# A change to a kernel

A Trainium2 kernel in raw Bass. Each change is traced through the code before it is run; then its result is given, and at the end why.

## The inputs

From the reference program:

~~~python
kernel_name = 'mk_decoder_preln_d2_seqx_r8_f08f6e'
~~~

The reference program's inputs, by name, type and shape:

~~~text
x: float32 [8, 128, 128]
ctx_768: float32 [8, 77, 96]
L0_attn_Wq: float32 [128, 1024]
L0_attn_Wkv: float32 [128, 2048]
L0_attn_Wo: float32 [1024, 128]
L0_attn_bo: float32 [128]
L0_attn_rel_emb: float32 [32, 16]
L0_xattn_Wq: float32 [128, 128]
L0_xattn_bq: float32 [128]
L0_xattn_Wk: float32 [96, 128]
L0_xattn_bk: float32 [128]
L0_xattn_Wv: float32 [96, 128]
L0_xattn_bv: float32 [128]
L0_xattn_Wo: float32 [128, 128]
L0_xattn_bo: float32 [128]
L0_ffn_gate_w: float32 [16, 128]
L0_ffn_expert_bias: float32 [16]
L0_ffn_w_gate: float32 [16, 128, 128]
L0_ffn_w_up: float32 [16, 128, 128]
L0_ffn_w_down: float32 [16, 128, 128]
L0_ffn_shared_gate_w: float32 [128, 128]
L0_ffn_shared_up_w: float32 [128, 128]
L0_ffn_shared_down_w: float32 [128, 128]
L1_attn_Wqkv: float32 [128, 384]
L1_attn_bqkv: float32 [384]
L1_attn_Wout: float32 [128, 128]
L1_attn_bout: float32 [128]
L1_attn_gamma: float32 [128]
L1_attn_beta: float32 [128]
L1_attn_W1: float32 [128, 512]
L1_attn_b1: float32 [512]
L1_attn_W2: float32 [512, 128]
L1_attn_b2: float32 [128]
L1_xattn_Wq: float32 [128, 128]
L1_xattn_bq: float32 [128]
L1_xattn_Wk: float32 [96, 128]
L1_xattn_bk: float32 [128]
L1_xattn_Wv: float32 [96, 128]
L1_xattn_bv: float32 [128]
L1_xattn_Wo: float32 [128, 128]
L1_xattn_bo: float32 [128]
L1_ffn_Wg: float32 [128, 8]
L1_ffn_W1: float32 [8, 128, 512]
L1_ffn_b1: float32 [8, 512]
L1_ffn_W2: float32 [8, 512, 128]
L1_ffn_b2: float32 [8, 128]
~~~

## The kernel

This version passes the check below. Parts that the changes do not touch are left out, as marked.

~~~python
from contextlib import ExitStack
import numpy as np
import concourse.bass as bass
from concourse import mybir
F32 = mybir.dt.float32
BF16 = mybir.dt.bfloat16
F32R = mybir.dt.float32r
ALU = mybir.AluOpType
ACT = mybir.ActivationFunctionType
AX = mybir.AxisListType.X
P = 128
B = 8
T = B * P
PAIRS = B // 2
PT2 = 2 * P
H = 16
DH0 = 64
DH = P // H
NKV = 77
CKV = 96
# ... lines 21 to 38 left out
def shape_constants():
# ... lines 40 to 42 left out
    for _, rows, h0, nh in BLOCKS:
        at = 0
# ... lines 45 to 61 left out
    earlier = (np.arange(P)[:, None] < np.arange(P)[None, :]).astype(np.float32)
# ... lines 63 to 66 left out
    at = 0
    for reps, stride in ((2, 2), (4, 4), (4, 8), (2, 16)):
        for _ in range(reps):
# ... lines 70 to 74 left out
def program(nc, a, out, scratch, spread0, kstack):
# ... lines 76 to 84 left out
    sb, _, gsem = tools(ctx, "")
    x_all = sb("x_all", [P, B, P])
    xn_all = sb("xn_all", [P, B, P])
    xnT_all = sb("xnT_all", [P, T])
# ... lines 89 to 97 left out
    cols = sb("cols", [P, 24])
    ctx_kT = [sb(f"ctx_kT{l}", [P, B, NKV]) for l in range(2)]
    vx = [sb(f"vx{l}", [NKV, B, H, VW]) for l in range(2)]
    wqx = [sb(f"wqx{l}", [P, P]) for l in range(2)]
    wox = [sb(f"wox{l}", [P, P]) for l in range(2)]
    wq_three = [sb(f"wq_three{l}", [P, 4, CKV]) for l in range(2)]
    pick = sb("pick", [CKV, E0, P], BF16)
    ident_bf = sb("ident_bf", [P, P], BF16)
    earlier = sb("earlier", [P, P], BF16)
# ... lines 107 to 128 left out
    HB = B // 2
    def norm_vector(dve, n):
        for h in range(2):
# ... lines 132 to 138 left out
            dve.tensor_scalar(var[:, half], mv[:, half, 1], LN_EPS, None, ALU.add).then_inc(mv_done, 1)
        for b in range(B):
            dve.wait_ge(rstd_done, 2 * n + b // HB + 1)
            dve.tensor_scalar(xn_all[:, b, :], x_all[:, b, :], mv[:, b, 0:1], rstd[:, b:b + 1],
                              ALU.subtract, ALU.mult).then_inc(normed, 1)
# ... lines 144 to 152 left out
    def norm_scalar(act, n, turned, half=None):
        for j in range(2) if half is None else (half,):
            act.wait_ge(turn_done, B * n + 4 * j + 4)
            act.activation(xnT_all[:, 512 * j:512 * j + 512], turned[j], ACT.Copy).then_inc(copied, 1)
# ... lines 157 to 179 left out
    def setup_and_bias(bias0, w0, ctx0):
        wq, wkv, wo = w0
        ctxT, wv = ctx0
        with ExitStack() as st:
# ... lines 184 to 215 left out
            def _(act):
                act.dma_start(ctxT[0:CKV, :], a["ctxT"]).then_inc(ld_ctx, 16)
                for l, tag in ((0, "L0_xattn_"), (1, "L1_xattn_")):
                    act.dma_start(wk[:, l, :], a[tag + "Wk"]).then_inc(ld_ctx, 16)
                    act.dma_start(wv[0:CKV, P * l:P * l + P], a[tag + "Wv"]).then_inc(ld_ctx, 16)
                act.dma_start(consts[:, :], a["consts"]).then_inc(ld_ctx, 16)
                act.dma_start(cols[:, :], a["cols"]).then_inc(ld_ctx, 16)
# ... lines 223 to 225 left out
                for l in range(2):
                    for j in range(2):
# ... lines 228 to 230 left out
                        act.activation(ctx_kT[l][:, 4 * j:4 * j + 4, :], p_k[2 * l + j][:, 0:4 * NKV], ACT.Identity,
                                       bias=cols[:, 3 * l + 1:3 * l + 2]).then_inc(k_out, 1)
# ... lines 233 to 244 left out
            def _(dve):
                for l in range(2):
                    dve.memset(vx[l][:, :, :, DH], 1.0).then_inc(ones_set, 1)
                dve.memset(ctxT[CKV:CKV + 1, :], 1.0).then_inc(ones_set, 1)
# ... lines 249 to 258 left out
    def attention0(bias0, w0, ctx0, setup_sems):
# ... lines 260 to 264 left out
        WIDE = NG * DH0
        TURN, VALUE, OUT = 3, 4, 5
        with ExitStack() as st:
# ... lines 268 to 292 left out
            ob = ps("pv", (P, 4, P))
# ... lines 294 to 302 left out
            def rest_loads(sp):
                sp.dma_start(wo[:, :, :], a["L0_attn_Wo"].rearrange("(c p) n -> p c n", p=P)).then_inc(ld_rest, 16)
                n = 1
                for l, tag in ((0, "L0_xattn_"), (1, "L1_xattn_")):
                    sp.dma_start(wqx[l][:, :], a[tag + "Wq"]).then_inc(ld_rest, 16)
                    sp.dma_start(wox[l][:, :], a[tag + "Wo"]).then_inc(ld_rest, 16)
                    sp.dma_start(wq_three[l][:, :, :].rearrange("p g m -> p (g m)"), a[f"wq_three{l}"]).then_inc(ld_rest, 16)
                    n += 1
                    sp.dma_start(wv[CKV:CKV + 1, P * l:P * l + P], a[tag + "bv"].rearrange("(o n) -> o n", o=1)).then_inc(
                        ld_rest, 16)
                    n += 3
                for k, name in enumerate(("L0_attn_bo", "L0_xattn_bo", "L1_attn_bout", "L1_attn_b2", "L1_attn_gamma",
# ... lines 315 to 318 left out
            def raw_part(what, hg):
                at = slice(WIDE * hg, WIDE * hg + WIDE)
                return (wq[:, at], wkv[:, at], wkv[:, H * DH0 + WIDE * hg:H * DH0 + WIDE * hg + WIDE])[what]
            def part(w, what, hg):
                return w[:, what, WIDE * hg:WIDE * hg + WIDE]
            @block.tensor
            def _(pe):
                def fill(f, what):
# ... lines 327 to 339 left out
                    hi, lo = part(w_hi, what, hg), part(w_lo, what, hg)
                    for j in range(2):
                        out = fb[k % 2][:, PT2 * j:PT2 * j + PT2]
                        if what < 2:
                            x = [k[:, PT2 * i:PT2 * i + PT2] for k in (x_hi, x_lo)]
# ... lines 345 to 348 left out
                        else:
                            x = [k[:, PT2 * i + P * j:PT2 * i + P * j + P] for k in (x_hi, x_lo)]
# ... lines 351 to 354 left out
                def context_values(c):
# ... lines 356 to 359 left out
                    for j in range(2):
                        b = 2 * c + j
                        mm = pe.matmul(fb[c % 2][0:NKV, PT2 * j:PT2 * j + PT2], ctxT[:, NKV * b:NKV * b + NKV],
# ... lines 363 to 366 left out
                for n in range(G + OUT + 1):
                    f, b = divmod(n, 2)
                    if n < G:
# ... lines 370 to 372 left out
                        for h in range(NG):
                            row = slice(DH0 * (h % 2), DH0 * (h % 2) + DH0)
                            at = slice(P * b, P * b + P)
                            mm = pe.matmul(score[h % 2][:, h // 2, :], qT[f % 2][row, h // 2, at],
                                           kT[f % 2][row, h // 2, at], start=True, stop=True)
# ... lines 378 to 398 left out
                    if 0 <= t < G:
# ... lines 400 to 403 left out
                        for h in range(NG):
                            mm = pe.matmul(ob[DH0 * (h % 2):DH0 * (h % 2) + DH0, h // 2, :],
# ... lines 406 to 427 left out
            def _(act):
# ... lines 429 to 448 left out
                def rows_high(i, pairs):
                    at = slice(PT2 * i, PT2 * (i + pairs))
                    act.activation(x_hi[:, at], xnT_all[:, at], ACT.Copy).then_inc(S["x_hi_out"], pairs)
# ... lines 452 to 454 left out
                for hg in range(2):
                    for what in range(3):
                        act.activation(part(w_hi, what, hg), raw_part(what, hg), ACT.Copy).then_inc(S["w_hi_out"], 1)
# ... lines 458 to 460 left out
                for n in range(G + OUT + 1):
# ... lines 462 to 476 left out
                    if n < G:
# ... lines 478 to 480 left out
                        for h in range(NG):
                            act.activation(p[n % 4][:, h, :], s[n % 2][:, h, :], ACT.Exp,
                                           bias=least[:, n % 4, h:h + 1]).then_inc(S["exp_done"], 1)
# ... lines 484 to 488 left out
            def _(dve):
                def rows_low(i, pairs):
                    at = slice(PT2 * i, PT2 * (i + pairs))
                    dve.wait_ge(S["x_hi_out"], i + pairs)
                    dve.tensor_tensor(x_lo[:, at], xnT_all[:, at], x_hi[:, at].bitcast(F32),
                                      ALU.subtract).then_inc(S["x_lo_out"], pairs)
                rows_low(0, 1)
                for hg in range(2):
                    for what in range(3):
                        dve.wait_ge(S["w_hi_out"], 3 * hg + what + 1)
                        dve.tensor_tensor(part(w_lo, what, hg), raw_part(what, hg),
                                          part(w_hi, what, hg).bitcast(F32), ALU.subtract).then_inc(S["w_lo_out"], 1)
                for n in range(G + OUT + 2):
                    t = n - OUT - 2
                    if 0 <= t < G and t % 8 == 7:
# ... lines 504 to 507 left out
                        dve.tensor_tensor(xp, yb[:, 2:4, :], xp, ALU.add).then_inc(S["x_out"], 1)
                    if n < G:
# ... lines 510 to 513 left out
                        for half in range(2):
                            own_heads = slice(half, NG, 2)
                            dve.tensor_tensor(s[n % 2][:, own_heads, :], score[half][:, 0:2, :],
                                              bias0[:, NG * hg + half:NG * hg + NG:2, :], ALU.add).then_inc(S["biased"], 1)
# ... lines 518 to 521 left out
                    if 0 <= t < G:
                        dve.wait_ge(S["exp_done"], NG * (t + 1))
                        dve.tensor_reduce(total[:, t % 4, :], p[t % 4][:, :, :], AX, ALU.add).then_inc(S["sum_done"], 1)
# ... lines 525 to 529 left out
                    if 0 <= t < G:
# ... lines 531 to 534 left out
                        dve.tensor_copy(oT[:, b, 2 * hg:2 * hg + 2, :], ob[:, 0:2, :]).then_inc(S["oT_out"], 1)
# ... lines 536 to 538 left out
            def _(sp):
# ... lines 540 to 545 left out
                def load_expert(e):
                    sp.dma_start(raw[e % 2][:, :], a["experts0"][e].rearrange("p k m -> p (k m)")).then_inc(
                        S[f"landed{e % 2}"], 16)
                def store_part(m, to, which, stored):
                    l, half = divmod(m, 2)
                    for g in range(4):
                        sp.dma_start(kstack[l, HB * half:HB * half + HB, 32 * to:32 * to + 32, g, :].rearrange(
# ... lines 553 to 572 left out
            def _(pool):
                def split_late(k):
                    hg, what = 2 + k // 3, k % 3
                    hi, lo, full = part(w_hi, what, hg), part(w_lo, what, hg), raw_part(what, hg)
                    pool.tensor_tensor(hi, full, free(one[:, :], [[0, WIDE]]), ALU.mult).then_inc(S["w_hi_late"], 1)
                    pool.wait_ge(S["w_hi_late"], k + 1)
                    pool.tensor_tensor(lo, full, hi.bitcast(F32), ALU.subtract).then_inc(S["w_lo_late"], 1)
                def split_keys(l):
# ... lines 581 to 585 left out
                    pool.tensor_tensor(k_lo[:, :], whole, k_hi[:, :].bitcast(F32), ALU.subtract).then_inc(S["k_split"], 1)
# ... lines 587 to 599 left out
                def split_expert(e):
                    hi, lo = (k[:, e, :, :].rearrange("p k m -> p (k m)") for k in (we_hi, we_lo))
                    pool.wait_ge(S[f"landed{e % 2}"], 16 * (e // 2 + 1))
                    pool.tensor_tensor(hi, raw[e % 2][:, :], free(one[:, :], [[0, 3 * P]]), ALU.mult).then_inc(we_split, 1)
                    pool.wait_ge(we_split, 2 * e + 1)
                    pool.tensor_tensor(lo, raw[e % 2][:, :], hi.bitcast(F32), ALU.subtract).then_inc(we_split, 1)
# ... lines 606 to 610 left out
                for n in range(G):
# ... lines 612 to 625 left out
                    if n == 4:
                        pool.wait_ge(ld_rest, 16 * REST_LOADS)
                        pool.tensor_tensor(x_all[:, :, :], x_all[:, :, :], free(bo_a0, [[0, B], [1, P]]),
                                           ALU.add).then_inc(S["bo_added"], 1)
        return mine
    def cross_attention(l, loads=None, past_sems=(), ahead=None):
        SC = float(DH) ** -0.5
        STEPS = 2 * B
        SLOTS = B + 2
        KEYS = 4
# ... lines 636 to 642 stand in the diff
            s = [sb(f"s{j}", [P, 2, HG, NKV]) for j in range(2)]
            p = [sb(f"p{j}", [P, 2, HG, NKV]) for j in range(2)]
            pT = [sb(f"pT{j}", [NKV, 2, HG * P]) for j in range(2)]
            m = [sb(f"m{j}", [P, 2, HG]) for j in range(2)]
            oS = [sb(f"oS{j}", [P, 4 * P]) for j in range(2)]
            r = sb("r", [P, H])
            o = [sb(f"o{j}", [P, P]) for j in range(2)]
            oT = [sb(f"oT{j}", [P, P]) for j in range(2)]
            sbk = [ps(f"score{j}", (P, 2, 512)) for j in range(2)]
            tb = ps("turn", (P, 2, 512))
            ob = ps("pv", (P, 4 * P))
            bk = ps("back", (P, 4 * P))
            back = bk[:, :].rearrange("p (h c) -> p h c", c=32)
            norms[0] += 1
            norm = norms[0]
            turned = [tb[:, j, :] for j in range(2)]
            SPARE = HG * NKV
# ... lines 660 to 675 stand in the diff
            if past_sems:
                nc.clear_and_free_semaphores(past_sems)
            block = st.enter_context(nc.Block())
            def batch_at(n, lag):
                b, odd = divmod(n - lag, 2)
# ... lines 681 to 710 stand in the diff
                    sp.wait_ge(S["scores_done"], since["scores_done"] + 2 * (b - KEYS) + 2)
                    keys(b)
            @block.tensor
            def _(pe):
# ... lines 715 to 723 stand in the diff
                first(0)
                first(1)
                norm_tensor(pe, norm, turned, half=1)
                for n in range(2 * SLOTS + 5):
# ... lines 728 to 743 stand in the diff
                        if n >= STEPS:
                            pe.wait_ge(S["shifted"], since["shifted"] + STEPS)
                        else:
                            pe.wait_ge(S[bank_read], since[bank_read] + n - 1)
                        if b >= 1:
                            pe.wait_ge(S["x_out"], since["x_out"] + b)
                        pe.matmul(sbk[n % 2][:, 0, SPARE:SPARE + P], oT[b % 2][:, :], wox[l][:, :], start=True,
                                  stop=True).then_inc(S["y_done"], 1)
                    if n < STEPS:
# ... lines 753 to 755 left out
                        if n % 2 == 0:
                            pe.wait_ge(S[f"ks_landed{b % KEYS}"], since[f"ks_landed{b % KEYS}"] + 16 * (b // KEYS + 1))
                        for u in range(2):
                            g = 2 * (n % 2) + u
                            mm = pe.matmul(sbk[n % 2][:, u, 0:HG * NKV], qs[:, g, P * b:P * b + P],
                                           ks[b % KEYS][:, g, :], start=True, stop=True)
                        mm.then_inc(S["scores_done"], 1)
                    k, odd = divmod(n - 6, 2)
                    if not odd and 0 <= k < SLOTS:
                        if k < B:
                            pe.wait_ge(S["normed"], since["normed"] + k + 1)
                            mm = pe.transpose(bk[:, 0:P], o[k % 2][:, :], ident)
                        else:
                            pe.wait_ge(S["oT_out"], since["oT_out"] + B)
                            pe.wait_ge(S["xT_out"], since["xT_out"] + k - 2)
                        if k >= 2:
                            pe.wait_ge(S["xn_done"], since["xn_done"] + k - 1)
                            mm = pe.transpose(bk[:, P:2 * P], xn_all[:, k - 2, :], ident)
                        mm.then_inc(S["slot_done"], 1)
                    k = n - 2
                    if 0 <= k < STEPS:
# ... lines 777 to 780 left out
                        for u in range(2):
                            hg = 2 * (k % 2) + u
                            for j in range(HG):
                                mm = pe.matmul(ob[32 * j:32 * j + VW, P * hg:P * hg + P], vx[l][:, b, HG * hg + j, :],
# ... lines 785 to 796 left out
                    if b is not None:
# ... lines 798 to 800 left out
                        if b >= 3:
                            pe.wait_ge(S["xT_out"], since["xT_out"] + b - 2)
                        for hg in range(4):
                            mm = pe.transpose(bk[:, P * hg:P * hg + P], oS[b % 2][:, P * hg:P * hg + P], ident)
                        mm.then_inc(S["back_done"], 1)
                    if ahead is not None and n >= STEPS + 2 and n % 2 == 0:
                        for b in range(0 if n == STEPS + 2 else n // 2 - 5, n // 2 - 4):
                            pe.wait_ge(S["xT_out"], since["xT_out"] + b + 1)
                            ahead.logits(pe, b, tb)
            @block.scalar
            def _(act):
                act.preload_act_table(ACT.Exp)
                def first_high(g):
                    act.wait_ge(S["first_done"], since["first_done"] + g + 1)
                    act.activation(qs[:, g, 0:PT2], first_bank(g), ACT.Identity,
                                   bias=cols[0:CKV, 16 + 4 * l + g:17 + 4 * l + g]).then_inc(S["first_hi"], 1)
                norm_scalar(act, norm, turned, half=0)
                first_high(0)
                first_high(1)
# ... lines 820 to 831 stand in the diff
                        if k < B:
                            if k >= 2:
                                act.wait_ge(S["y_done"], since["y_done"] + k - 1)
                            act.activation(oT[k % 2][:, :], bk[:, 0:P], ACT.Copy).then_inc(S["oT_out"], 1)
                        if k >= 2:
                            act.activation(xnT_all[:, P * (k - 2):P * (k - 1)], bk[:, P:2 * P],
                                           ACT.Copy).then_inc(S["xT_out"], 1)
                    if ahead is not None and n in (STEPS + 3, 2 * SLOTS + 4):
                        half = 0 if n == STEPS + 3 else 1
                        act.wait_ge(S["xT_out"], since["xT_out"] + HB * (half + 1))
                        ahead.high_half(act, half)
                    b = batch_at(n, 3)
                    if b is not None:
# ... lines 845 to 847 left out
                        act.activation(oS[b % 2][:, :], ob[:, :], ACT.Copy).then_inc(S["o_out"], 1)
# ... lines 849 to 857 left out
                            act.wait_ge(S["turn_done"], since["turn_done"] + n - 1)
                        act.activation(p[n % 2][:, :, :, :], s[n % 2][:, :, :, :], ACT.Exp,
                                       scale=SC).then_inc(S["exp_done"], 1)
            @block.vector
            def _(dve):
                norm_vector(dve, norm)
                def first_low(g):
                    low = slice(64, CKV)
                    dve.wait_ge(S["first_hi"], since["first_hi"] + g + 1)
                    dve.scalar_tensor_tensor(out=qs[low, g, 0:PT2], in0=first_bank(g)[low, :],
# ... lines 868 to 878 stand in the diff
                for n in range(2 * B + 8):
# ... lines 880 to 889 stand in the diff
                        if n >= 2:
                            dve.wait_ge(S["exp_done"], since["exp_done"] + n - 1)
                        if l == 0:
                            dve.tensor_scalar(s[n % 2][:, :, :, :], scores(n), CLAMP / SC, -CLAMP / SC, ALU.min,
                                              ALU.max).then_inc(S["scores_read"], 1)
                        else:
                            dve.tensor_reduce(m[n % 2][:, :, :], scores(n), AX, ALU.max).then_inc(S["max_done"], 1)
                    b = batch_at(n, 7)
                    if b is not None:
                        dve.wait_ge(S["y_done"], since["y_done"] + b + 1)
                        dve.wait_ge(S["with_bias"], since["with_bias"] + 1)
                        dve.tensor_tensor(x_all[:, b, :], sbk[n % 2][:, 0, SPARE:SPARE + P], x_all[:, b, :],
                                          ALU.add).then_inc(S["x_out"], 1)
# ... lines 903 to 906 left out
                    if n < STEPS:
# ... lines 908 to 911 left out
                        else:
                            dve.wait_ge(S["max_done"], since["max_done"] + n + 1)
                            dve.tensor_tensor(s[n % 2][:, :, :, :], scores(n), maxima,
                                              ALU.subtract).then_inc(S["shifted"], 1)
                    if b is not None:
# ... lines 917 to 919 left out
                        dve.tensor_scalar(var[:, b:b + 1], mv[:, b, 1:2], LN_EPS, None,
                                          ALU.add).then_inc(S["var_done"], 1)
                    b = batch_at(n, 5)
                    if b is not None:
# ... lines 924 to 926 left out
                        if b >= 2:
                            dve.wait_ge(S["slot_done"], since["slot_done"] + b - 1)
# ... lines 929 to 935 left out
            def _(pool):
                norm_gpsimd(pool, norm)
                pool.wait_ge(normed, B * (norm + 1))
                pool.tensor_tensor(x_all[:, :, :], x_all[:, :, :], free(bo, [[0, B], [1, P]]),
                                   ALU.add).then_inc(S["with_bias"], 1)
                if ahead is not None:
                    ahead.splits(pool)
                for n in range(2 * B + 8):
                    maxima = free(m[n % 2][:, 0, 0:1], [[HG, 2], [1, HG], [0, NKV]])
                    if l == 0 and n < STEPS:
                        pool.wait_ge(S["max_done"], since["max_done"] + n + 1)
                        pool.tensor_tensor(s[n % 2][:, :, :, :], s[n % 2][:, :, :, :], maxima,
                                           ALU.subtract).then_inc(S["shifted"], 1)
                    b = batch_at(n, 8)
                    if b is not None:
# ... lines 951 to 954 left out
                        pool.tensor_scalar(xn_all[:, b, :], x_all[:, b, :], mv[:, b, 0:1], rstd[:, b:b + 1],
                                           ALU.subtract, ALU.mult).then_inc(S["xn_done"], 1)
# ... lines 957 to 965 left out
    with ctx:
        with ExitStack() as early:
            sb0, _, _ = tools(early, "w0_")
            bias0 = sb0("bias", [P, H, P])
            w0 = (sb0("wq", [P, H * DH0]), sb0("wkv", [P, 2 * H * DH0]), sb0("wo", [P, 8, P]))
            ctx0 = (sb0("ctxT", [CKV + 1, B * NKV]), sb0("wv", [CKV + 1, 2 * P]))
# ... lines 972 to 974 left out
        mixture0(nc, tools, spread0, x_all, xnT_all, consts, tables, we_hi, we_lo, we_split)
        attention1(nc, a, tools, layer_norm, x_all, xn_all, xnT_all, consts, rows, cols, eps_pow, pick)
        mixture1(nc, a, tools, cross_attention, x_all, xn_all, xnT_all, consts, tables)
        store()
def split_weights(dve, comb, experts, parts, rest, split, before=0):
    left, n = comb, before
    for k in range(3):
        part = parts[:, :, 32 * k:32 * k + experts]
        dve.tensor_copy(part, left).then_inc(split, 1)
        n += 1
        dve.wait_ge(split, n)
        if k < 2:
            dve.tensor_tensor(rest[:, :, 0:experts], left, part, ALU.subtract).then_inc(split, 1)
# ... lines 988 to 990 left out
def mixture0(nc, tools, spread, x_all, xnT_all, consts, tables, w_hi, w_lo, w_split):
    ident = consts[:, 0:P]
    _, _, _, _, gate_w, ebias, _, _, _, routing = tables
    HALF = T // 2
    HB = B // 2
# ... lines 996 to 1002 left out
    with ExitStack() as st:
        sb, ps, sem = tools(st, "e0_")
        x_hi, x_lo = (sb(n, [P, T], F32R) for n in ("x_hi", "x_lo"))
# ... lines 1006 to 1009 left out
        wT = sb("wT", [E0, T])
# ... lines 1011 to 1019 left out
        names = ("scored", "step", "combined", "spread_out", "gate_done", "up_done", "gated", "weighted", "made",
                 "hi_done", "lo_done", "y_done", "yT_out", "turn_done", "added") + tuple(f"c_landed{j}" for j in range(NC))
        S = {n: sem(n) for n in names} | routing
# ... lines 1023 to 1026 left out
        def _(sp):
            for half in range(2):
                part = slice(HALF * half, HALF * half + HALF)
                sp.wait_ge(S["wT_ready"], half + 1)
                sp.dma_start(spread[:, part], wT[:, part]).then_inc(S["spread_out"], 16)
                sp.wait_ge(S["spread_out"], 16 * (half + 1))
                for u in range(N):
# ... lines 1034 to 1039 left out
                    sp.dma_start(c[k % NC][:, :], spread[e:e + 1, part].to_broadcast([P, HALF])).then_inc(
                        S[f"c_landed{k % NC}"], 16)
        @block.tensor
        def _(pe):
# ... lines 1044 to 1078 left out
            for b in range(B):
                mm = pe.matmul(logits[:, b, :], xnT_all[:, P * b:P * b + P], gate_w[:, :], start=True, stop=True)
# ... lines 1081 to 1095 left out
        def _(act):
# ... lines 1097 to 1101 left out
            def combine_out(half):
                part = slice(HALF * half, HALF * half + HALF)
                act.wait_ge(S["wT_turned"], half + 1)
                act.activation(wT[:, part], rb[0:E0, :], ACT.Copy).then_inc(S["wT_ready"], 1)
# ... lines 1106 to 1110 left out
            for half in range(2):
                part = slice(HALF * half, HALF * half + HALF)
                act.activation(x_hi[:, part], xnT_all[:, part], ACT.Copy).then_inc(S["x_hi_done"], 1)
# ... lines 1114 to 1139 left out
        def _(dve):
            for half in range(2):
                part = slice(HALF * half, HALF * half + HALF)
                dve.wait_ge(S["x_hi_done"], half + 1)
                dve.tensor_tensor(x_lo[:, part], xnT_all[:, part], x_hi[:, part].bitcast(F32),
                                  ALU.subtract).then_inc(S["x_lo_done"], 1)
# ... lines 1146 to 1151 left out
            def route(half):
                mine = range(HB * half, HB * half + HB)
                at = slice(HB * half, HB * half + HB)
                own_values(dve.tensor_tensor(sel[:, at, :], scores[:, at, :], free(ebias[:, :], [[0, HB], [1, E0]]), ALU.add))
                own_values(*[dve.max(best[:, b, :], sel[:, b, :]) for b in mine])
                own_values(*[dve.match_replace(left[:, b, :], best[:, b, :], sel[:, b, :], LOWEST) for b in mine])
                own_values(dve.tensor_tensor(mask[:, at, :], left[:, at, :], sel[:, at, :], ALU.not_equal))
                own_values(dve.tensor_tensor(mask[:, at, :], mask[:, at, :], scores[:, at, :], ALU.mult))
                own_values(dve.tensor_reduce(total[:, at], mask[:, at, :], AX, ALU.add))
                own_values(dve.reciprocal(inv[:, at], total[:, at]))
                dve.scalar_tensor_tensor(out=comb[:, at, :], in0=mask[:, at, :], scalar=ROUTE_SCALE,
# ... lines 1163 to 1175 left out
            def low_part(u):
# ... lines 1177 to 1179 left out
                dve.tensor_tensor(h_lo[u % 2][:, :], h[u % 2][:, :], h_hi[u % 2][:, :].bitcast(F32),
                                  ALU.subtract).then_inc(S["lo_done"], 1)
            def add_out(half):
                dve.wait_ge(S["turn_done"], half + 1)
                xp = x_all[:, HB * half:HB * half + HB, :]
                dve.tensor_tensor(xp, rb[:, :].rearrange("p (b d) -> p b d", d=P), xp, ALU.add).then_inc(S["added"], 1)
# ... lines 1186 to 1195 left out
def attention1(nc, a, tools, layer_norm, x_all, xn_all, xnT_all, consts, rows, cols, eps_pow, pick):
# ... lines 1197 to 1202 left out
    SPLIT = 512
# ... lines 1204 to 1213 left out
    HB = B // 2
# ... lines 1215 to 1219 left out
    with ExitStack() as top:
        sb, _, top_sem = tools(top, "a1_")
# ... lines 1222 to 1228 left out
        qs = [sb(f"qs{j}", [P, P]) for j in range(2)]
# ... lines 1230 to 1256 left out
        with ExitStack() as st:
# ... lines 1258 to 1261 left out
            ob = [k[:, 0:H * (DH + 1)].rearrange("p (h d) -> p h d", h=H) for k in pv]
# ... lines 1263 to 1280 left out
            def _(pe):
# ... lines 1282 to 1298 left out
                def body(i, first, steps):
                    last = isinstance(i, int) and i == PAIRS
                    for n in steps:
# ... lines 1302 to 1314 left out
                        if here(first, last, k):
# ... lines 1316 to 1321 left out
                            for j, (col, n_rows, _, _) in enumerate(GBLOCKS[g]):
                                at = col - SPLIT * g
# ... lines 1324 to 1369 left out
            def _(act):
                act.preload_act_table(ACT.Exp)
                for h in range(2):
                    for k, j in enumerate((1, 0)):
                        act.wait_ge(S["qk_done"], 2 * h + k + 1)
                        act.activation((q, kk)[j][:, HT * h:HT * h + HT], sbk[2 * h + j][:, :], ACT.Identity,
                                       bias=cols[:, 6 + j:7 + j]).then_inc(S["qk_out"], 1)
# ... lines 1377 to 1382 left out
                act.activation(qs[0][:, :], q[:, 0:P], ACT.Copy).then_inc(S["q_ready"], 1)
# ... lines 1384 to 1410 left out
                for h in range(2):
                    act.wait_ge(S["oT_done"], HB * (h + 1))
                    act.activation(oT[:, HT * h:HT * h + HT], sbk[h][:, :], ACT.Identity,
                                   bias=cols[:, 8:9]).then_inc(S["oT_out"], 1)
                for h in range(2):
# ... lines 1416 to 1418 left out
                    for f in range(NF):
                        act.wait_ge(S["up_done"], NF * h + f + 1)
                        act.activation(rl[:, f, HT * h:HT * h + HT], sbk[f][:, :], ACT.Relu,
                                       bias=cols[:, 9 + f:10 + f]).then_inc(S["relu_done"], 1)
            @block.gpsimd
            def _(pool):
                for half in range(2):
                    pool.wait_ge(S["qk_out"], 2 * half + 1)
                    with pool.Fori(HB * half, HB * half + HB, 1) as b:
                        for h0, nh, stride, col in CLASSES:
                            keys = P // stride
# ... lines 1430 to 1440 left out
            def _(dve):
                dve.memset(q[:, T:T + P], 0.0).then_inc(S["vm_set"], 1)
# ... lines 1443 to 1445 left out
                for h in range(2):
                    dve.wait_ge(S["v_done"], h + 1)
                    for r0, r1, h0, h1 in ((0, P, 0, 10), (0, 64, 10, 14), (64, 80, 14, 16)):
                        src = tb[h][r0:r1, :, DH * h0:DH * h1].rearrange("p b (h d) -> p b h d", d=DH)
# ... lines 1450 to 1452 left out
                def body(i, first, steps):
                    last = isinstance(i, int) and i == PAIRS
                    for n in steps:
                        if not last:
# ... lines 1457 to 1459 left out
                            for h0, nh, stride, col in GROUPS[g]:
                                keys, c0 = P // stride, col - SPLIT * g
# ... lines 1462 to 1466 left out
                            for k, (h0, nh, stride, col) in enumerate(GROUPS[g]):
                                keys, c0 = P // stride, col - SPLIT * g
                                dve.wait_ge(S["max_done"], NSH * i + before + k + 1)
                                dve.tensor_tensor(free(s[n][:, c0:c0 + nh * keys], [[keys, nh], [1, keys]]),
                                                  free(sbk[n][:, c0:c0 + nh * keys], [[keys, nh], [1, keys]]),
                                                  free(m[:, b, h0:h0 + nh], [[1, nh], [0, keys]]),
                                                  ALU.subtract).then_inc(S["shifted"], 1)
                        b, g = divmod(n - NORM, 2)
                        if g == 1 and here(first, last, b):
                            dve.wait_ge(S["pv_done"], NGP * i + 2 * b + 2)
                            dve.reciprocal(r[:, b % 2, :], ob[b % 2][:, :, DH]).then_inc(S["recip_done"], 1)
# ... lines 1478 to 1490 left out
                def norm(k, h, dst, add, done):
# ... lines 1492 to 1494 left out
                    dve.tensor_scalar(var[:, HB * h:HB * h + HB], mv[:, HB * h:HB * h + HB, 1], LN_EPS, None,
                                      ALU.add).then_inc(S["var_ready"], 1)
# ... lines 1497 to 1499 left out
                    for b in of_half:
                        dve.scalar_tensor_tensor(out=dst[:, b, :], in0=y[:, b, :], scalar=rstd[:, b:b + 1], in1=add(b),
                                                 op0=ALU.mult, op1=ALU.add).then_inc(done, 1)
# ... lines 1503 to 1517 left out
def mixture1(nc, a, tools, cross_attention, x_all, xn_all, xnT_all, consts, tables):
    ident = consts[:, 0:P]
    rank = consts[:, 2 * P + 2 * H:2 * P + 2 * H + E1]
    pick, ident_bf, earlier, ones, _, _, wg, b2, x_done, routing = tables
    NF = FF // P
    with ExitStack() as top:
        sb, _, top_sem = tools(top, "m1_")
# ... lines 1525 to 1537 left out
        landed = [top_sem(f"landed{j}") for j in range(2)]
        b1_landed = [top_sem(f"b1_landed{j}") for j in range(2)]
        def load(sp, j, e):
            sp.dma_start(w1[j][:, :], a["L1_ffn_W1"][bass.ds(e, 1), :, :].rearrange(
                "o p m -> (o p) m")).then_inc(landed[j], 16)
            sp.dma_start(w2[j][:, :, :], a["L1_ffn_W2"][bass.ds(e, 1), :, :].rearrange(
                "o (f p) d -> (o p) f d", p=P)).then_inc(landed[j], 16)
# ... lines 1545 to 1551 left out
        HALF = T // 2
# ... lines 1553 to 1555 left out
        def split(pool, hi, lo, full, done, count):
            pool.tensor_tensor(hi, full, free(one[:, :], [[0, FF]]), ALU.mult).then_inc(done, 1)
            pool.wait_ge(done, 2 * count + 1)
            pool.tensor_tensor(lo, full, hi.bitcast(F32), ALU.subtract).then_inc(done, 1)
# ... lines 1560 to 1563 left out
        class Ahead:
            def splits(self, pool):
                pool.memset(one[:, :], 1.0).then_inc(one_ready, 1)
                pool.wait_ge(one_ready, 1)
                for j in range(2):
                    pool.wait_ge(landed[j], 32)
# ... lines 1570 to 1579 left out
            def high_half(self, act, half):
                part = slice(HALF * half, HALF * half + HALF)
                act.activation(x_hi[:, part], xnT_all[:, part], ACT.Copy).then_inc(routing["x_hi_done"], 1)
            def low_half(self, dve, half):
                part = slice(HALF * half, HALF * half + HALF)
                dve.wait_ge(routing["x_hi_done"], half + 3)
                dve.tensor_tensor(x_lo[:, part], xnT_all[:, part], x_hi[:, part].bitcast(F32),
                                  ALU.subtract).then_inc(routing["x_lo_done"], 1)
        ahead = Ahead()
        cross_attention(1, loads, ahead=ahead)
        with ExitStack() as st:
# ... lines 1591 to 1619 left out
            def _(pe):
# ... lines 1621 to 1624 left out
                def hidden(u, k, j, lot, first=False):
                    half = k % 2
                    part = slice(HALF * half, HALF * half + HALF)
                    if half == 0:
                        pe.wait_ge(S["w1_split"], 2 * (2 * lot + j + 1))
                    for f in range(NF):
                        if not first or k >= 1:
                            pe.wait_ge(S["gelu_done"], NF * (u - 1) + f + 1)
                        product(hb[f][:, :], w1_hi[j][:, P * f:P * f + P], w1_lo[j][:, P * f:P * f + P],
                                x_hi[:, part], x_lo[:, part]).then_inc(S["h_done"], 1)
# ... lines 1635 to 1699 left out
            def _(act):
                def gelus(u, k, j, lot, first=False):
# ... lines 1702 to 1708 left out
                    for f in range(NF + 1):
                        if f < NF:
                            act.wait_ge(S["h_done"], NF * u + f + 1)
                            act.activation(h[half][f], hb[f][:, :], ACT.Gelu,
                                           bias=b1[j][:, f:f + 1]).then_inc(S["gelu_done"], 1)
# ... lines 1714 to 1839 left out
def kernel(**inputs):
# ... lines 1841 to 1853 left out
    for l, n in enumerate(("L0_xattn_bq", "L1_xattn_bq")):
        three[4 * l:4 * l + 4, 0:CKV] = np.tile(g[n].reshape(4, 1, 32), (1, 3, 1)).reshape(4, CKV)
    arrays["cols"] = np.ascontiguousarray(np.concatenate(
        [np.stack([g[n] for n in names]), g["L1_attn_bqkv"].reshape(3, P), g["L1_attn_b1"].reshape(4, P), pad, three]).T)
    for l in range(2):
        wq = g[f"L{l}_xattn_Wq"].reshape(P, 4, 1, 32)
        arrays[f"wq_three{l}"] = np.ascontiguousarray(np.tile(wq, (1, 1, 3, 1)).reshape(P, 4 * CKV))
# ... lines 1861 to 1871 left out
~~~

## The check

Each version is built for the chip and then run in the instruction-level simulator with its race detector on. The run must end, and the outputs must be finite and agree with the reference within bounds. A version can fail by a data race, a semaphore race, a deadlock, NaN or inf, wrong values, a read of memory that it has not written, or a refusal by the build. The simulator fills memory that was never written with NaN and refuses most reads of bytes that still belong to an earlier tile.

## Change 1, to the kernel above

~~~diff
--- before.py
+++ after.py
@@ -636,7 +636,7 @@
         bo = (bo_x0, bo_x1)[l]
         with ExitStack() as st:
             sb, ps, sem = tools(st, f"x{l}_")
-            LATER = T - PT2
+            LATER = T - 2 * PT2
             q_hi, q_lo = (sb(n, [P, LATER], F32R) for n in ("q_hi", "q_lo"))
             qs = sb("qs", [CKV, 4, T], F32R)
             ks = [sb(f"ks{j}", [CKV, 4, HG * NKV], F32R) for j in range(KEYS)]
@@ -660,16 +660,15 @@
             names = ("q_done", "q_out", "scores_done", "scores_read", "max_done", "shifted", "exp_done", "turn_done",
                      "turned_out", "pv_done", "o_out", "back_done", "recip_done", "normed", "slot_done", "oT_out",
                      "y_done", "with_bias", "x_out", "stats_done", "aggr_done", "var_done", "rstd_done", "xn_done",
-                     "xT_out", "pv_zeroed", "q_hi_out", "q_lo_out", "first_done", "first_hi", "first_lo") + tuple(
-                         f"qs_landed{j}" for j in range(2)) + tuple(f"ks_landed{j}" for j in range(KEYS))
+                     "xT_out", "pv_zeroed", "q_hi_out", "q_lo_out", "first_done", "first_hi", "first_lo",
+                     "second_done", "second_hi", "second_lo", "qs_landed") + tuple(f"ks_landed{j}" for j in range(KEYS))
             if not xsem:
                 xsem.update({n: gsem("x_" + n) for n in names})
             S = xsem
-            one_layer = {"q_done": 2, "q_hi_out": 2, "q_lo_out": 2, "with_bias": 1, "pv_zeroed": 1, "slot_done": SLOTS}
+            one_layer = {"q_done": 1, "q_hi_out": 1, "q_lo_out": 1, "qs_landed": 16 * 12, "with_bias": 1, "pv_zeroed": 1, "slot_done": SLOTS}
             one_layer |= {n: STEPS for n in ("scores_done", "scores_read", "max_done", "shifted", "exp_done",
                                              "turn_done", "turned_out", "pv_done")}
-            one_layer |= {n: 4 for n in ("first_done", "first_hi", "first_lo")}
-            one_layer |= {f"qs_landed{j}": 16 * 12 for j in range(2)}
+            one_layer |= {n: 4 for n in ("first_done", "first_hi", "first_lo", "second_done", "second_hi", "second_lo")}
             one_layer |= {f"ks_landed{j}": 16 * (B // KEYS) for j in range(KEYS)}
             since = {n: l * one_layer.get(n, B) for n in names}
             bank_read = "scores_read" if l == 0 else "shifted"
@@ -681,30 +680,21 @@
                 return b if not odd and 0 <= b < B else None
             def scores(n):
                 return sbk[n % 2][:, :, 0:HG * NKV].rearrange("p u (h k) -> p u h k", h=HG)
-            def later_part(j):
-                at = slice(0, PT2) if j == 0 else slice(PT2, LATER)
-                return at, slice(at.start + PT2, at.stop + PT2)
             def first_bank(g):
                 return sbk[g // 2][0:CKV, g % 2, 0:PT2]
-            def later_bank(j):
-                return bk[:, 0:PT2] if j == 0 else ob[:, :]
+            def second_bank(g):
+                return bk[0:CKV, PT2 * (g % 2):PT2 * (g % 2) + PT2]
             @block.sync
             def _(sp):
                 def keys(b):
                     sp.dma_start(ks[b % KEYS][:, :, :].bitcast(F32), kstack[l, b]).then_inc(S[f"ks_landed{b % KEYS}"], 16)
-                keys(0)
-                keys(1)
-                for j in range(2):
-                    at, to = later_part(j)
-                    landed = S[f"qs_landed{j}"]
-                    for part, (src, out) in enumerate(((q_hi, "q_hi_out"), (q_hi, "q_hi_out"), (q_lo, "q_lo_out"))):
-                        sp.wait_ge(S[out], since[out] + j + 1)
-                        for g in range(4):
-                            sp.dma_start(qs[32 * part:32 * part + 32, g, to].bitcast(F32),
-                                         src[32 * g:32 * g + 32, at].bitcast(F32)).then_inc(landed, 16)
-                    if j == 0:
-                        for b in range(2, KEYS):
-                            keys(b)
+                for b in range(KEYS):
+                    keys(b)
+                for part, (src, out) in enumerate(((q_hi, "q_hi_out"), (q_hi, "q_hi_out"), (q_lo, "q_lo_out"))):
+                    sp.wait_ge(S[out], since[out] + 1)
+                    for g in range(4):
+                        sp.dma_start(qs[32 * part:32 * part + 32, g, 2 * PT2:T].bitcast(F32),
+                                     src[32 * g:32 * g + 32, :].bitcast(F32)).then_inc(S["qs_landed"], 16)
                 if loads is not None:
                     loads(sp)
                 for b in range(KEYS, B):
@@ -715,9 +705,12 @@
                 def first(g):
                     pe.matmul(first_bank(g), wq_three[l][:, g, :], xnT_all[:, 0:PT2], start=True,
                               stop=True).then_inc(S["first_done"], 1)
-                def later(j):
-                    _, to = later_part(j)
-                    pe.matmul(later_bank(j), wqx[l][:, :], xnT_all[:, to], start=True,
+                def second(g):
+                    mm = pe.matmul(second_bank(g), wq_three[l][:, g, :], xnT_all[:, PT2:2 * PT2], start=True, stop=True)
+                    if g % 2 == 1:
+                        mm.then_inc(S["second_done"], 2)
+                def later():
+                    pe.matmul(ob[:, :], wqx[l][:, :], xnT_all[:, 2 * PT2:T], start=True,
                               stop=True).then_inc(S["q_done"], 1)
                 norm_tensor(pe, norm, turned, half=0)
                 pe.wait_ge(copied, 2 * norm + 1)
@@ -728,16 +721,21 @@
                     if n == 1:
                         first(2)
                         first(3)
-                        later(0)
                         pe.wait_ge(copied, 2 * norm + 2)
-                        later(1)
+                        later()
+                        second(0)
+                        second(1)
                     if n == 2:
+                        pe.wait_ge(S["second_lo"], since["second_lo"] + 2)
+                        second(2)
+                        second(3)
                         pe.wait_ge(S["pv_zeroed"], since["pv_zeroed"] + 1)
                     if n < 2:
                         pe.wait_ge(S["first_lo"], since["first_lo"] + 2 * n + 2)
-                    if n in (4, 8):
-                        landed = f"qs_landed{n // 4 - 1}"
-                        pe.wait_ge(S[landed], since[landed] + 16 * 12)
+                    if n == 4:
+                        pe.wait_ge(S["second_lo"], since["second_lo"] + 4)
+                    if n == 8:
+                        pe.wait_ge(S["qs_landed"], since["qs_landed"] + 16 * 12)
                     b = batch_at(n, 7)
                     if b is not None:
                         pe.wait_ge(S["oT_out"], since["oT_out"] + b + 1)
@@ -820,12 +818,17 @@
                 norm_scalar(act, norm, turned, half=1)
                 first_high(2)
                 first_high(3)
-                for j in range(2):
-                    at, _ = later_part(j)
-                    act.wait_ge(S["q_done"], since["q_done"] + j + 1)
-                    act.activation(q_hi[:, at], later_bank(j), ACT.Identity,
-                                   bias=cols[:, 3 * l:3 * l + 1]).then_inc(S["q_hi_out"], 1)
+                act.wait_ge(S["q_done"], since["q_done"] + 1)
+                act.activation(q_hi[:, :], ob[:, :], ACT.Identity,
+                               bias=cols[:, 3 * l:3 * l + 1]).then_inc(S["q_hi_out"], 1)
+                def second_high(g):
+                    act.wait_ge(S["second_done"], since["second_done"] + 2 * (g // 2) + 2)
+                    act.activation(qs[:, g, PT2:2 * PT2], second_bank(g), ACT.Identity,
+                                   bias=cols[0:CKV, 16 + 4 * l + g:17 + 4 * l + g]).then_inc(S["second_hi"], 1)
                 for n in range(2 * SLOTS + 5):
+                    if 1 <= n <= 2:
+                        second_high(2 * n - 2)
+                        second_high(2 * n - 1)
                     k, odd = divmod(n - 6, 2)
                     if not odd and 0 <= k < SLOTS:
                         act.wait_ge(S["slot_done"], since["slot_done"] + k + 1)
@@ -868,11 +871,17 @@
                                              scalar=cols[low, 16 + 4 * l + g:17 + 4 * l + g],
                                              in1=qs[low, g, 0:PT2].bitcast(F32), op0=ALU.add,
                                              op1=ALU.subtract).then_inc(S["first_lo"], 1)
-                def later_low(j):
-                    at, _ = later_part(j)
-                    dve.wait_ge(S["q_hi_out"], since["q_hi_out"] + j + 1)
-                    dve.scalar_tensor_tensor(out=q_lo[:, at], in0=later_bank(j), scalar=cols[:, 3 * l:3 * l + 1],
-                                             in1=q_hi[:, at].bitcast(F32), op0=ALU.add,
+                def second_low(g):
+                    low = slice(64, CKV)
+                    dve.wait_ge(S["second_hi"], since["second_hi"] + g + 1)
+                    dve.scalar_tensor_tensor(out=qs[low, g, PT2:2 * PT2], in0=second_bank(g)[low, :],
+                                             scalar=cols[low, 16 + 4 * l + g:17 + 4 * l + g],
+                                             in1=qs[low, g, PT2:2 * PT2].bitcast(F32), op0=ALU.add,
+                                             op1=ALU.subtract).then_inc(S["second_lo"], 1)
+                def later_low():
+                    dve.wait_ge(S["q_hi_out"], since["q_hi_out"] + 1)
+                    dve.scalar_tensor_tensor(out=q_lo[:, :], in0=ob[:, :], scalar=cols[:, 3 * l:3 * l + 1],
+                                             in1=q_hi[:, :].bitcast(F32), op0=ALU.add,
                                              op1=ALU.subtract).then_inc(S["q_lo_out"], 1)
                 first_low(0)
                 first_low(1)
@@ -880,10 +889,12 @@
                     if n == 1:
                         first_low(2)
                         first_low(3)
-                        for j in range(2):
-                            later_low(j)
-                        dve.wait_ge(S["q_lo_out"], since["q_lo_out"] + 2)
+                        later_low()
+                        dve.wait_ge(S["q_lo_out"], since["q_lo_out"] + 1)
                         dve.memset(ob[:, :], 0.0).then_inc(S["pv_zeroed"], 1)
+                    if 1 <= n <= 2:
+                        second_low(2 * n - 2)
+                        second_low(2 * n - 1)
                     maxima = free(m[n % 2][:, 0, 0:1], [[HG, 2], [1, HG], [0, NKV]])
                     if n < STEPS:
                         dve.wait_ge(S["scores_done"], since["scores_done"] + n + 1)
~~~

### Trace

1. The diff, hunk by hunk.
   - `LATER = T - 2 * PT2` goes from 768 to 512, so `q_hi` and `q_lo` become [128, 512].
   - Names: `second_done`, `second_hi`, `second_lo` and one `qs_landed` replace `qs_landed0/1`. The per-layer counts become `q_done`, `q_hi_out`, `q_lo_out` 1, `qs_landed` 192 and the three `second_*` 4.
   - `later_part` and `later_bank` go. `second_bank(g)` is columns 0:256 or 256:512 of `bk`, rows 0:96.
   - SP: four `keys`, then 12 DMAs into `qs[..., 512:1024]`.
   - PE: `second(g)` into `bk` at n=1 and n=2, one `later()` into `ob`, new waits at n=2, 4 and 8.
   - ACT: one `q_hi` copy from `ob`, then `second_high` at n=1 and n=2.
   - DVE: one `later_low`, then `second_low` at n=1 and n=2.

2. Shapes. T=1024 and PT2=256. `later()` writes `ob[:, :]`, 512 fp32 or 2 KiB, one bank, from `xnT_all[:, 512:1024]`. Each DMA moves [32, 512] to [32, 512]. `second` writes [96, 256] from a [128, 96] stationary and a [128, 256] moving operand. The columns of `qs` split into 0:256 (first), 256:512 (second) and 512:1024 (DMA), which covers T with no overlap. SBUF use falls: `q_hi` and `q_lo` each lose 1 KiB per partition.

3. Counts over one layer. `second` increments by 2 at g=1 and g=3: total 4. `second_high` and `second_low` add 1 for each g: total 4. `qs_landed` gets 3 × 4 × 16 = 192, and PE waits for `since + 16 * 12`, the full total. No partial count of `qs_landed` is used, so increments of several DMAs cannot satisfy it early. Layer 1 starts from `since` = 4, 1 and 192, which agree. The list gains two semaphores net; whether they fit cannot be summed, since allocations elsewhere are left out.

4. Are the `qs` columns written before the score matmuls read them? Scores use `qs[:, g, P * b:P * b + P]`, b = n//2. For n=0..3 this is columns 0:256, guarded by `first_lo`. For n=4..7 it is 256:512, and PE waits `second_lo` + 4 at n=4. Each `second_low(g)` waited for `second_hi` g+1, so both writers are behind that wait. For n=8..15 it is 512:1024, and PE waits 192 at n=8. The last trip, n=15, reads 896:1024. Closed by the waits at n=4 and n=8.

5. Can the new waits close a cycle?
   - PE at n=1 issues `first(2)`, `first(3)`, `later()`, `second(0)`, `second(1)`, then waits `first_lo` 4. ACT serves `first_high(2)`, `first_high(3)` and `q_hi` before its loop.
   - ACT n=0 runs exp(0), whose shifted scores come from DVE n=0 (and Pool when l is 0). ACT n=1 then needs `second_done` 2, already issued by PE.
   - DVE n=1 runs `first_low(2)`, `first_low(3)`, `later_low`, the memset, then `second_low(0)` and `second_low(1)`, fed by ACT n=1.
   - PE n=2 waits `second_lo` 2, issues `second(2)` and `second(3)`, and raises `second_done` to 4. ACT n=2 and DVE n=2 follow.
   ACT's exp(1) needs the scores of n=1, which PE issues without DVE n=2. No printed dependence turns back.

6. `ob`: PE's `later()`, then ACT waits `q_done`, DVE waits `q_hi_out`, and DVE waits for its own `q_lo_out` before `memset(ob)`. PE waits `pv_zeroed` at n=2 before the first PV at k=0. Every hand-over has a wait.

7. `bk` against PE. ACT waits for `second_done` 2 before g=0 as well as g=1, so it does not read while `second(1)` writes. `second(2)` waits for `second_lo` 2, behind the reads of ACT and DVE of the first pair. The two `start=True` matmuls of a pair share a bank, and the Trainium skill's PSUM page says that a first matmul clears bits, not data; neither accumulates, so `second(0)`'s values stay. The lag of the back transposes is left out. Its guard `xT_out + b - 2` beside slot k = b - 1 fits lag 4, so b=0 would fall at n=4, after `second_lo` 4.

8. `bk` between ACT and DVE. ACT issues, back to back:
   `second_high(2 * n - 2)`
   `second_high(2 * n - 1)`
   The first raises `second_hi` to 1. DVE's `second_low(0)` waits only for `since + g + 1` = 1. From then DVE may read `second_bank(0)[64:96]` = `bk[64:96, 0:256]`, while ACT reads `second_bank(1)` = `bk[0:96, 256:512]`. Does anything hold either back? ACT's `second_high(1)` waits `second_done` 2, already met, and not `second_lo`. DVE does not wait `second_hi` 2. So nothing orders them. n=2 repeats it with g=2 and g=3; there DVE can be waiting at the top of its loop when `second_hi` reaches 3.

9. Do those reads meet in one bank and quadrant? `bk` is [128, 512] fp32, 2 KiB per partition, one bank; both halves lie in it. The partitions in common are 64 to 95, one quadrant. The PSUM page of the Trainium skill states that a ScalarE read with a VectorE read of one bank and quadrant collides, disjoint columns included, and that the chip does not arbitrate. The bytes are disjoint and both accesses are reads, so a check by address alone would stay silent; only a check by bank would report it.

10. Did the removed arrangement have the same overlap? `later_bank(0)` was `bk` and `later_bank(1)` was `ob`, so DVE read one bank while ACT read the other. `first_bank(g)` is `sbk[g // 2][..., g % 2, ...]` with 512 columns per index, again two banks for a pair. The change is what puts both members of a pair into one bank without ordering the two readers.

11. Remaining operands. `second_low` reads PSUM and SBUF at start partition 64, one PSUM tensor input, and writes `qs[64:96]` over its own `in1`, after `second_hi`. ACT writes `qs` from partition 0. `cols[0:CKV, 16 + 4 * l + g]` exists for l up to 1 and g up to 3, at most column 23 of 24. `xnT_all[:, 256:512]` is in the half covered by `copied` 1, and its later rewrites begin with slot k=2 at n=10.

12. Weighing. Counts, column coverage, PE ordering and progress close. One fault remains: ACT's `second_high(1)` or `second_high(3)` and DVE's `second_low(0)` or `second_low(2)` read one PSUM bank and quadrant with no order between them. It depends on the detector counting reads against reads, which leaves real room for a pass. The forecast is a PSUM bank conflict in `bk`, first possible at n=1 of layer 0.

Verdict before the run: it fails with a data race (chance of passing: 45 in 100).

### Result

The version failed with a data race.

~~~text
PsumBankConflict: PSUM bank conflict (core 0): DVE READ(x0_back) and the earlier Activation READ(x0_back) both use PSUM bank 7, partitions 64-95, and nothing orders them: the earlier instruction is Activation instruction #252 and engine DVE is only synchronized with Activation instructions through #251.
Prior Instruction I-3062 : ACT Activation wait:S[x_second_done]>=2 out=[dt.float32r@x0_qs_set+1280:[[4096, 96], [1, 256]]] in=[dt.float32@x0_back_set+256:[[512, 96], [1, 256]], dt.float32@cols_set+17:[[24, 96], [1, 1]], 1, 0] func=ActivationFunctionType.Identity  update:S[x_second_hi]++1
Current Instruction I-3274 : DVE TensorScalarPtr wait:S[x_second_hi]>=1 out=[dt.float32r@x0_qs_set+262400:[[4096, 32], [1, 256]]] in=[dt.float32@x0_back_set+32768:[[512, 32], [1, 256]], dt.float32@cols_set+1552:[[24, 32], [1, 1]], dt.float32@x0_qs_set+262400:[[4096, 32], [1, 256]]] op0=AluOpType.add reverse0=False op1=AluOpType.subtract reverse1=False apply_transpose=False is_tensor_scalar_addr=False is_scalar_tensor_tensor=True is_tensor_tensor_scan=False negate_second_output=False  update:S[x_second_lo]++1
~~~

## Trying a fix

Step 8 of the trace found it. Activation #252 is `second_high(1)`, reading `x0_back` at column 256. The DVE instruction is `second_low(0)`, whose `x_second_hi` wait for 1 orders it only after #251. The wait must cover the whole pair, also for g=2.

~~~diff
--- before.py
+++ after.py
@@ -874,5 +874,5 @@
                 def second_low(g):
                     low = slice(64, CKV)
-                    dve.wait_ge(S["second_hi"], since["second_hi"] + g + 1)
+                    dve.wait_ge(S["second_hi"], since["second_hi"] + 2 * (g // 2) + 2)
                     dve.scalar_tensor_tensor(out=qs[low, g, PT2:2 * PT2], in0=second_bank(g)[low, :],
                                              scalar=cols[low, 16 + 4 * l + g:17 + 4 * l + g],
~~~

DVE now reads `bk` only after both ACT reads of a pair, and `second(2)` still waits for both DVE reads, so ACT cannot return to the bank early. ACT issues the two copies with no DVE result needed between them, so no cycle appears. Counts and space stay as they were. What remains is a fault hidden behind the first, in the left-out back transposes or in the semaphore total; both look unlikely. Chance of passing: 88 in 100.

The patched version passed the check.

The pass confirms that waiting for both ACT reads of a pair removes the conflict and that no other fault stops this check; the patched version was not run on a chip. It is a cure and keeps the whole change. It gives up the overlap of `second_low(0)` or `second_low(2)` with the pair's second copy. The forecast's "left-out back transposes" is wrong: `pe.transpose(bk[:, P * hg:P * hg + P]` is printed; the line that sets its lag and the lines at the head of its branch are left out.

## Why change 1 failed

The deciding rule is on the PSUM page of the Trainium skill: a ScalarE read and a VectorE read of one bank and quadrant collide when they run at once, disjoint columns included. Before the change, bank choice kept such readers apart: `later_bank` gave `bk` and `ob`. On trn2 such collisions were measured as error 1004 and mostly wrong data. A chip is exposed whenever the reads overlap; this kernel was not run there.

The trace in hindsight. The forecast was right, and steps 8 and 9 decided it. One detail of step 11 is false: slot k=2 at n=10 rewrites `xnT_all[:, 0:128]`, since ACT writes `xnT_all[:, P * (k - 2):P * (k - 1)]`; columns 256:512 are rewritten only from slot k=4, at n=14. That is later still, so the conclusion of the step stands. The counts recompute: `qs_landed` 3 × 4 × 16 = 192, four for each `second_*`, and 17 + 4 + 3 = 24 as the slice end in `cols`.

The result settles step 12's doubt whether reads against reads are reported: they are. Step 7's lag of 4 for the back transposes was inferred from a printed guard because the line that sets it is left out, and step 3 could not form the semaphore total; the pass of the patched version shows that neither stops this check. Step 10's point also holds.

To carry over. When a change packs two results into one PSUM bank and ScalarE and VectorE both read them, check that a wait, on either engine, orders each VectorE read against every ScalarE read of that bank in the same 32-partition quadrant, not only against the read of the same columns; two unordered reads of disjoint columns still conflict.
